# A change to a kernel

A Trainium2 kernel in raw Bass. Each change is traced through the code before it is run; then its result is given, and at the end why.

## The inputs

From the reference program:

~~~python
kernel_name = 'mk_lm_tower_d1_tok_ids256_r4_1cde92'
~~~

The reference program's inputs, by name, type and shape:

~~~text
x: int32 [64, 128]
L0_tok_freq_bands: float32 [32]
L0_tok_w1: float32 [64, 128]
L0_tok_b1: float32 [128]
L0_tok_gamma: float32 [128]
L0_tok_beta: float32 [128]
L0_tok_w2: float32 [128, 64]
L0_tok_b2: float32 [64]
L0_attn_in_proj_w: float32 [644, 64]
L0_attn_conv_w: float32 [384, 1, 4]
L0_attn_conv_b: float32 [384]
L0_attn_dt_bias: float32 [4]
L0_attn_A_log: float32 [4]
L0_attn_D: float32 [4]
L0_attn_norm_w: float32 [256]
L0_attn_out_proj_w: float32 [64, 256]
L0_ffn_Wg: float32 [8, 64]
L0_ffn_bg: float32 [8]
L0_ffn_W1: float32 [8, 256, 64]
L0_ffn_b1: float32 [8, 256]
L0_ffn_W2: float32 [8, 64, 256]
L0_ffn_b2: float32 [8, 64]
~~~

## The kernel

This version passes the check below. Parts that the changes do not touch are left out, as marked.

~~~python
from contextlib import ExitStack
import numpy as np
import concourse.bass as bass
from concourse import mybir
F32 = mybir.dt.float32
F16 = mybir.dt.float16
I32 = mybir.dt.int32
U32 = mybir.dt.uint32
ALU = mybir.AluOpType
ACT = mybir.ActivationFunctionType
AX = mybir.AxisListType
NSEQ, T = 64, 128
D, HID = 64, 128
NF = 32
DI, NH, HD, NS, KW = 256, 4, 64, 64, 4
NXBC = DI + 2 * NS
NIN = DI + NXBC + NH
E, EH = 8, 256
GB = 4
NG = NSEQ // GB
GT = GB * T
NK = 3 * NF + 1
PAD = 3
SW = PAD + T + 1
NQ = 2 * E
LN_EPS = 1e-5
WSCALE = 256.0
MASKED = -1e30
NCH = 4
NP = E // 2
def constants():
# ... lines 32 to 36 left out
    dft[:, 0] = np.tile(cos, (1, 3))
    dft[:, 1] = np.tile(-sin, (1, 3))
# ... lines 39 to 44 left out
    upto = (s[:, None] <= s[None, :])
    return {
# ... lines 47 to 51 left out
        "iota": np.tile(np.arange(E, dtype=np.float32), (128, 1)),
    }
def build(nc, inp, out):
    with ExitStack() as ctx:
        def sb(name, shape, dt=F32):
            return ctx.enter_context(nc.sbuf_tensor(name, shape, dt))
        def sem(name):
            return ctx.enter_context(nc.semaphore(name))
        bank = [ctx.enter_context(nc.psum_tensor(f"bank{i}", [128, 512], F32)) for i in range(8)]
        ident = sb("ident", [128, 128])
        mask = sb("mask", [128, T])
        upto = sb("upto", [128, T])
# ... lines 64 to 81 left out
        dtbias = sb("dtbias", [128, NH])
        aneg = sb("aneg", [128, NH])
# ... lines 84 to 111 left out
        cs = sb("cs", [128, NSEQ * NH])
# ... lines 113 to 124 left out
        csT = sb("csT", [128, 2, T])
        cs_dram = nc.dram_tensor("cs_dram", [NSEQ * NH, T], F32).ap()
# ... lines 127 to 156 left out
        share_dram = nc.dram_tensor("share_dram", [E, GT], F32).ap()
# ... lines 158 to 170 left out
        sp = [ysq_flat[:, i * NSEQ * NH:(i + 1) * NSEQ * NH] for i in range(3)]
# ... lines 172 to 189 left out
        aexp = sem("aexp")
# ... lines 191 to 210 left out
        dt_copied = sem("dt_copied")
        sp_dve = sem("sp_dve")
        sp_act = sem("sp_act")
        cs_ps = sem("cs_ps")
        cs_ready = sem("cs_ready")
        csT_ps = sem("csT_ps")
        csT_ready = sem("csT_ready")
        cs_saved = sem("cs_saved")
# ... lines 219 to 278 left out
        token_loads = [
            (ident[:, :], inp["ident"]),
            (w2x[:, 0, :], inp["tw2"]), (b2x[:, 0, :], inp["tb2"].partition_broadcast(128)),
            (gamma[:, :], inp["gamma"].rearrange("(p a) -> p a", a=1)),
# ... lines 283 to 289 left out
        big_loads = [
            (dtbias[:, :], inp["dtbias"].partition_broadcast(128)),
            (aneg[:, :], inp["alog"].partition_broadcast(128)),
            (dskip[:, :], inp["dskip"].partition_broadcast(128)),
            (mask[:, :], inp["mask"]), (upto[:, :], inp["upto"]), (iota[:, :], inp["iota"]),
            (pairs[:, :], inp["pairs"]),
            (normw[:, :], inp["normw"].rearrange("(a p) -> p a", a=2)),
# ... lines 297 to 303 left out
        ]
        NIDS, NTOKEN, NMIXER, NBIG = len(ids_loads), len(token_loads), len(mixer_loads), len(big_loads)
        DVE_TURNS = [1, 3, 5, 7, 9]
        def half(q):
            return 2 * (2 * (q // 4) + q % 2) + (q % 4) // 2
        def hid_done(q, f):
            on_act = [t for t in range(NQ) if t not in DVE_TURNS]
            done, turns = (hid_dve, DVE_TURNS) if q in DVE_TURNS else (hid_act, on_act)
            return done, len(turns) * f + (turns.index(q) + 1)
        def live(g):
            return not isinstance(g, int) or 0 <= g < NG
        def at(k, n):
            return isinstance(k, int) and k == n
        def after(g, n):
            return not isinstance(g, int) or g >= n
        def stretch(eng, step, lead, unroll, tail):
            for k in range(lead):
                step(k, k % unroll)
            with eng.Fori(0, (NG - lead) // unroll) as i:
                for s in range(unroll):
                    step(i * unroll + (lead + s), (lead + s) % unroll)
            for k in range(NG, NG + tail):
                step(k, k % unroll)
        T_LEAD, T_TAIL = 6, 5
        L_LEAD, L_TAIL = 4, 3
        @block.sync
        def _(sp_):
            for dst, src in ids_loads:
                sp_.dma_start(dst, src, allow_slow_non_contiguous=True).then_inc(ids_loaded, 16)
            for dst, src in token_loads:
                sp_.dma_start(dst, src, allow_slow_non_contiguous=True).then_inc(token_loaded, 16)
            for dst, src in mixer_loads:
                sp_.dma_start(dst, src, allow_slow_non_contiguous=True).then_inc(mixer_loaded, 16)
            sp_.wait_ge(bias_zeroed, 1)
            sp_.dma_start(bias_row[D - 1:D, :], inp["convb"].rearrange("(a c) -> a c", a=1)) \
               .then_inc(bias_loaded, 16)
            sp_.wait_ge(csT_ready, 1)
            sp_.dma_start(cs_dram.rearrange("(a p) t -> p a t", a=2), csT[:, :, :]).then_inc(cs_saved, 16)
            sp_.wait_ge(cs_saved, 16)
            def step(k, slot):
                m, f, r = k, k - 2, k - 4
                if live(m):
                    if after(m, 1):
                        sp_.wait_ge(exponent_ready, m * GB)
                    sp_.dma_start(csb[:, :, :], cs_dram[bass.ts(m, GB * NH), :].partition_broadcast(128)) \
                       .then_inc(csb_loaded, 16)
                if live(r):
                    sp_.wait_ge(res_ready, r + 1)
                    sp_.dma_start(out[bass.ts(r, GB)].rearrange("b t d -> t b d"), res[:, :, :]) \
                       .then_inc(stored, 16)
                if live(f):
                    sp_.wait_ge(combT_ready, f + 1)
                    if after(f, 1):
                        sp_.wait_ge(share_loaded, 32 * f)
                    sp_.dma_start(share_dram, combT[:, :]).then_inc(share_saved, 16)
                    if after(f, 1):
                        sp_.wait_ge(prod_ready, NP * f)
                    sp_.wait_ge(share_saved, 16 * f + 16)
                    for e in range(2):
                        sp_.dma_start(share[e * D:(e + 1) * D, :, :],
                                      share_dram.rearrange("(p e) t -> e p t", e=2)[e].partition_broadcast(D)) \
                           .then_inc(share_loaded, 16)
            stretch(sp_, step, L_LEAD, 1, L_TAIL + 1)
            sp_.wait_ge(stored, 16 * NG)
        @block.gpsimd
        def _(pool):
# ... lines 370 to 379 left out
            def inverse(c):
                cols = bass.ts(c, NSEQ // NCH)
                pool.tensor_tensor(inv[:, cols], m2[:, cols], mhalf_w[:, cols], ALU.pow).then_inc(inv_ready, 1)
            inverse(0)
            def step(k, slot):
                w, f, c = k, k - 1, k - 3
                ws, fs, cs_ = slot, (slot - 1) % 2, (slot - 1) % 2
                if live(w):
                    if isinstance(w, int):
                        pool.wait_ge(coef_ready, w // (NG // NCH) + 1)
                    if after(w, 2):
                        pool.wait_ge(h_ps, w - 1)
                    pool.tensor_tensor(wsc[:, ws], w1c[:, None, :].to_broadcast([NK, GB, HID]),
                                       coef[:, bass.ts(w, GB), None].to_broadcast([NK, GB, HID]),
                                       ALU.mult).then_inc(wsc_ready, 1)
                if isinstance(k, int) and k < NCH - 1:
                    inverse(k + 1)
                if live(f):
                    pool.wait_ge(var1_ready, f + 1)
                    if after(f, 2):
                        pool.wait_ge(hn_ready, f - 1)
                    pool.tensor_tensor(rstd1[:, fs], var1[:, fs], mhalf[:, :], ALU.pow).then_inc(rstd1_ready, 1)
                if live(c):
                    pool.wait_ge(h1_ready, c + 1)
                    if after(c, 2):
                        pool.wait_ge(ssq2_ready, c - 1)
                    pool.tensor_tensor(csq[:, cs_], h[:, c, :, 1, :], h[:, c, :, 1, :], ALU.mult) \
                        .then_inc(csq_ready, 1)
                if live(c):
                    pool.wait_ge(var2_ready, c + 1)
                    if after(c, 2):
                        pool.wait_ge(u_ready, c - 1)
                    pool.tensor_tensor(rstd2[:, cs_], var2[:, cs_], mhalf[:, :], ALU.pow).then_inc(rstd2_ready, 1)
                if at(k, 3):
                    pool.wait_ge(bigloaded, 16 * NBIG)
                    pool.tensor_tensor(dskip_eye[:, :, :], ident[:, None, :].to_broadcast([128, NH, T]),
                                       dskip[:, :, None].to_broadcast([128, NH, T]), ALU.mult).then_inc(skip_ready, 1)
                    pool.memset(ones[:, :], 1.0).then_inc(poolset, 1)
                    pool.memset(euler[:, :], float(np.e)).then_inc(poolc, 1)
                    pool.wait_ge(scaled, 2)
                    pool.tensor_tensor(ew1_lo[:, :], ew1[:, :], ew1_hi[:, :], ALU.subtract) \
                        .then_inc(expert_weights, 1)
            stretch(pool, step, T_LEAD, 2, T_TAIL)
            def lstep(k, slot):
                m, o, f, r = k, k - 1, k - 2, k - 3
                def skip(b):
                    if live(m):
                        pool.wait_ge(mix_ready, GB * m + (b + 1))
                        pool.tensor_tensor(dec[:, b], dec[:, b], dskip_eye[:, :, :], ALU.add).then_inc(skip_ready, 1)
                def add_pair(p):
                    if live(f):
                        pool.wait_ge(prod_ready, NP * f + (p + 1))
                        if p > 1:
                            pool.wait_ge(acc_sum, (NP - 1) * f + (p - 1))
                        pool.tensor_tensor(prod[:, 0, :], prod[:, 0, :], prod[:, p, :], ALU.add) \
                            .then_inc(acc_sum, 1)
                if live(r):
                    pool.wait_ge(prod_ready, NP * r + NP)
                    pool.wait_ge(acc_sum, (NP - 1) * r + (NP - 2))
                    if after(r, 1):
                        pool.wait_ge(out_ps, r)
                    pool.tensor_tensor(acc[:, :], prod[:, 0, :], prod[:, NP - 1, :], ALU.add).then_inc(acc_sum, 1)
                if live(f):
                    pool.wait_ge(gap_ready, f + 1)
                    pool.tensor_tensor(egap[:, :], euler[:, :], gap[:, :], ALU.pow).then_inc(egap_ready, 1)
                if live(o):
                    pool.wait_ge(ysq_ready, o + 1)
                    if after(o, 1):
                        pool.wait_ge(yssq_ps, o)
                    pool.tensor_tensor(ysum[:, :], ysq[:, 0, :], ysq[:, 1, :], ALU.add).then_inc(ysum_ready, 1)
                if live(o):
                    pool.wait_ge(yvar_ready, o + 1)
                    pool.tensor_tensor(yrstd[:, :], yvar[:, :], mhalf[:, :], ALU.pow).then_inc(yrstd_ready, 1)
                skip(0)
                skip(1)
                skip(2)
                if live(o):
                    pool.wait_ge(h2_ready, o + 1)
                    pool.tensor_tensor(hsq2[:, :, :], h[:, o, :, 1, :], h[:, o, :, 1, :], ALU.mult) \
                        .then_inc(hsq2_ready, 1)
                skip(3)
                if live(o):
                    pool.wait_ge(var3_ready, o + 1)
                    pool.tensor_tensor(rstd3[:, :], var3[:, :], mhalf[:, :], ALU.pow).then_inc(rstd3_ready, 1)
                add_pair(1)
                add_pair(2)
            stretch(pool, lstep, L_LEAD, 1, L_TAIL)
        @block.scalar
        def _(act):
            for dst, src in big_loads:
                act.dma_start(dst, src, allow_slow_non_contiguous=True).then_inc(bigloaded, 16)
            act.wait_ge(token_loaded, 16 * NTOKEN)
            def step(k, slot):
                f, b, d = k - 1, k - 2, k - 4
                fs, bs = (slot - 1) % 2, slot
                if live(f):
                    act.wait_ge(h_ps, f + 1)
                    if after(f, 2):
                        act.wait_ge(var1_ready, f - 1)
                    for j in range(GB):
                        ins = act.activation(hsq[:, fs, j, :], bank[fs][:, j * T:(j + 1) * T], ACT.Square,
                                             accum_out=ssq1[:, fs, j:j + 1])
                    ins.then_inc(ssq1_ready, 1)
                if live(d):
                    act.wait_ge(uT_ps, d + 1)
                    act.wait_ge(utset, 2)
                    uT = bank[5][:, :].rearrange("p (b t) -> p b t", b=GB)
                    act.activation(ut_pair[D:128, bass.ts(d, GB), PAD + 1:PAD + T + 1], uT[D:128], ACT.Copy) \
                       .then_inc(uhi_ready, 1)
                    act.activation(ut_parts[0:D, bass.ts(d, GB), PAD:PAD + T], uT[0:D], ACT.Copy) \
                       .then_inc(uhi_ready, 1)
                if live(b):
                    act.wait_ge(hnT_ps, b + 1)
                    if after(b, 2):
                        act.wait_ge(h1_ps, b - 1)
                    act.activation(gel[:, bs, :], bank[2 + bs][:, :], ACT.Gelu, bias=beta[:, :],
                                   scale=gamma[:, :]).then_inc(gel_ready, 1)
                if live(d):
                    act.wait_ge(uhi_ready, 2 * d + 2)
                    act.activation(ut_pair[0:D, bass.ts(d, GB), PAD:PAD + T],
                                   ut_parts[0:D, bass.ts(d, GB), PAD:PAD + T], ACT.Copy).then_inc(pair_ready, 1)
                if at(k, 2):
                    act.wait_ge(bigloaded, 16 * NBIG)
                    act.activation(ew1[:, :], ew1[:, :], ACT.Copy, scale=WSCALE).then_inc(scaled, 1)
                    act.wait_ge(scaled, 1)
                    act.activation(ew1_hi[:, :], ew1[:, :], ACT.Copy).then_inc(scaled, 1)
            stretch(act, step, T_LEAD, 2, T_TAIL)
            act.activation(aneg[:, :], aneg[:, :], ACT.Exp).then_inc(aexp, 1)
            act.wait_ge(sp_dve, 1)
            act.activation(sp[1][:, :], sp[1][:, :], ACT.Exp).then_inc(sp_act, 1)
            act.wait_ge(sp_dve, 2)
            act.activation(sp[0][:, :], sp[2][:, :], ACT.Ln).then_inc(sp_act, 1)
            def lstep(k, slot):
                m, o, f = k, k - 1, k - 2
                def relu(q):
                    if live(f):
                        act.wait_ge(hid_ps, NQ * f + (q + 1))
                        if q >= 4 or after(f, 1):
                            act.wait_ge(down_done, NQ * f + (q - 3))
                        act.activation(hid[:, q % 4, :], bank[4 + q % 2][:, :], ACT.Relu,
                                       bias=eb1[:, half(q):half(q) + 1]) \
                           .then_inc(hid_act, 1)
                def silu_x(i):
                    if i == 0 and after(m, 2):
                        act.wait_ge(y_ps, 2 * m - 2)
                    act.wait_ge(x_ps, 2 * m + (i + 1))
                    act.activation(xs[:, slot, 2 * i:2 * i + 2].rearrange("p b h d -> p (b h d)"), bank[2 * i][:, :],
                                   ACT.Silu, scale=1.0 / WSCALE).then_inc(xs_ready, 1)
                def silu_z(i):
                    act.wait_ge(z_ps, 2 * m + (i + 1))
                    if i == 0 and after(m, 1):
                        act.wait_ge(yg_ready, 2 * m)
                    act.activation(zs[:, i, :], bank[3 - i][:, :], ACT.Silu, scale=1.0 / WSCALE) \
                       .then_inc(zs_ready, 1)
                def decay(b):
                    if live(m):
                        act.wait_ge(exponent_ready, GB * m + (b + 1))
                        act.activation(dec[:, b], dec[:, b], ACT.Exp).then_inc(decay_ready, 1)
                if live(m):
                    silu_x(0)
# ... lines 540 to 577 left out
        def _(dve):
            count = [0]
            def link(ins):
                count[0] += 1
                ins.then_inc(dvec, 1)
                dve.wait_ge(dvec, count[0])
# ... lines 584 to 598 left out
            def coefficients(c):
                cols = bass.ts(c, NSEQ // NCH)
                dve.wait_ge(inv_ready, c + 1)
                link(dve.tensor_tensor(im2[0:NF, cols], m2[0:NF, cols], zero[0:NF, cols], ALU.subtract))
                link(dve.scalar_tensor_tensor(coef[0:NF, cols], im2[0:NF, cols], freq[:, :], inv[0:NF, cols],
                                              ALU.mult, ALU.mult))
                link(dve.tensor_tensor(coef[NF:2 * NF, cols], im[NF:2 * NF, cols], inv[NF:2 * NF, cols], ALU.mult))
                link(dve.tensor_tensor(re[2 * NF:, cols], re[2 * NF:, cols], inv[2 * NF:, cols], ALU.mult))
                dve.tensor_tensor(coef[2 * NF:3 * NF, cols], re[2 * NF:, cols], zero[2 * NF:, cols], ALU.add) \
                   .then_inc(coef_ready, 1)
# ... lines 609 to 616 left out
            def input_weights():
                dve.wait_ge(mixer_loaded, 16 * NMIXER)
                link(dve.tensor_tensor(win[:, :], win[:, :], wlast[:, :], ALU.subtract))
                link(dve.tensor_scalar(win[:, :], win[:, :], WSCALE, None, ALU.mult))
                dve.wait_ge(poolset, 2)
                for d0, s0, n in ((0, 0, DI), (DI, DI + NXBC, NH)):
                    link(dve.tensor_copy(wz_hi[:, d0:d0 + n], win[:, s0:s0 + n]))
                    link(dve.tensor_tensor(wz_lo[0:D, d0:d0 + n], win[0:D, s0:s0 + n], wz_hi[0:D, d0:d0 + n],
                                           ALU.subtract))
                dve.sem_inc(dt_weights, 1)
            def conv_weights(j):
                tap = taps[:, KW - 1 - j, :]
                link(dve.tensor_tensor(tap, win[:, DI:DI + NXBC], tap, ALU.mult))
                if j == 0:
                    dve.wait_ge(bias_loaded, 16)
                    link(dve.scalar_tensor_tensor(tap, bias_row[:, :], WSCALE, tap, ALU.mult, ALU.add))
                link(dve.tensor_copy(wc_hi[:, j, :], tap))
                rows = slice(0, D) if j % 2 == 0 else slice(D, 128)
                link(dve.tensor_tensor(wc_lo[rows, j // 2, :], tap[rows], wc_hi[rows, j, :], ALU.subtract))
                dve.sem_inc(mix_weights, 1)
            def late_weights():
                dve.wait_ge(bigloaded, 16 * NBIG)
                for a in range(2):
                    link(dve.tensor_scalar(wo[:, a, 0, :], wo[:, a, 0, :], normw[:, a:a + 1], None, ALU.mult))
                    link(dve.tensor_reduce(rowsum[:, 0:1], wo[:, a, 0, :], AX.X, ALU.add))
                    link(dve.tensor_scalar(rowsum[:, 1:2], rowsum[:, 0:1], -1.0 / D, None, ALU.mult))
                    link(dve.tensor_scalar(wo[:, a, 1, :], wo[:, a, 0, :], rowsum[:, 1:2], None, ALU.add))
                link(dve.tensor_scalar(wg[:, :], wg[:, :], WSCALE, None, ALU.mult))
                link(dve.tensor_copy(wg_hi[:, :], wg[:, :]))
                link(dve.tensor_tensor(wg_lo[:, :], wg[:, :], wg_hi[:, :], ALU.subtract))
                link(dve.tensor_scalar(eb1[:, :], eb1[:, :], WSCALE, None, ALU.mult))
                link(dve.tensor_scalar(ew2[:, :, :], ew2[:, :, :], 1.0 / WSCALE, None, ALU.mult))
                dve.sem_inc(expert_weights, 1)
            def step(k, slot):
                f, b, c, d, e = k - 1, k - 2, k - 3, k - 4, k - 5
                fs, bs, cs_, ds_ = (slot - 1) % 2, slot, (slot - 1) % 2, slot
                if live(b):
                    dve.wait_ge(rstd1_ready, b + 1)
                    if after(b, 2):
                        dve.wait_ge(hnT_ps, b - 1)
                    dve.tensor_tensor(hn[:, bs], bank[bs][:, :].rearrange("p (b c) -> p b c", b=GB),
                                      rstd1[:, bs, :, None].to_broadcast([128, GB, HID]),
                                      ALU.mult).then_inc(hn_ready, 1)
                if live(f):
                    dve.wait_ge(ssq1_ready, f + 1)
                    dve.tensor_scalar(var1[:, fs], ssq1[:, fs], 1.0 / HID, LN_EPS, ALU.mult, ALU.add) \
                       .then_inc(var1_ready, 1)
                if live(d):
                    dve.wait_ge(rstd2_ready, d + 1)
                    if after(d, 2):
                        dve.wait_ge(uT_ps, d - 1)
                    dve.tensor_tensor(udup[:, ds_, :, :, 0:D - 1],
                                      h[:, d, :, 1, None, 0:D - 1].to_broadcast([128, GB, 2, D - 1]),
                                      rstd2[:, ds_, :, None, None].to_broadcast([128, GB, 2, D - 1]),
                                      ALU.mult).then_inc(u_ready, 1)
                if live(e):
                    dve.wait_ge(dt_ps, e + 1)
                    dve.tensor_scalar(dt[:, bass.ts(e, GB * NH)], bank[6][:, 0:GB * NH], 1.0 / WSCALE, None,
                                      ALU.mult).then_inc(dt_copied, 1)
                if live(c):
                    dve.wait_ge(h1_ps, c + 1)
                    dve.tensor_tensor(h[:, c], bank[4][:, :].rearrange("p (b i d) -> p b i d", b=GB, i=2),
                                      b2x[:, None, :, :].to_broadcast([128, GB, 2, D]), ALU.add) \
                       .then_inc(h1_ready, 1)
                if live(d):
                    uT = bank[5][:, :].rearrange("p (b t) -> p b t", b=GB)
                    dve.wait_ge(uhi_ready, 2 * d + 1)
                    dve.tensor_tensor(ut_parts[D:128, bass.ts(d, GB), PAD:PAD + T], uT[D:128],
                                      ut_pair[D:128, bass.ts(d, GB), PAD + 1:PAD + T + 1], ALU.subtract) \
                       .then_inc(ulo_ready, 1)
                if live(c):
                    dve.wait_ge(csq_ready, c + 1)
                    dve.tensor_reduce(ssq2[:, cs_], csq[:, cs_], AX.X, ALU.add).then_inc(ssq2_ready, 1)
                    dve.wait_ge(ssq2_ready, c + 1)
                    dve.tensor_scalar(var2[:, cs_], ssq2[:, cs_], 1.0 / D, LN_EPS, ALU.mult, ALU.add) \
                       .then_inc(var2_ready, 1)
                if isinstance(k, int) and k < NCH - 1:
                    coefficients(k + 1)
                if at(k, 1):
                    input_weights()
                if isinstance(k, int) and 2 <= k < 2 + KW:
                    conv_weights(k - 2)
            stretch(dve, step, T_LEAD, 2, T_TAIL)
            dve.wait_ge(dt_copied, NG)
            dve.wait_ge(aexp, 1)
            link(dve.tensor_scalar(aneg[:, :], aneg[:, :], -1.0, None, ALU.mult))
            v = dt[:, :].rearrange("p (b h) -> p b h", h=NH)
            link(dve.tensor_tensor(v, v, dtbias[:, None, :].to_broadcast([128, NSEQ, NH]), ALU.add))
            dve.scalar_tensor_tensor(sp[1][:, :], dt[:, :], -1.0, dt[:, :], ALU.mult, ALU.min).then_inc(sp_dve, 1)
            dve.wait_ge(sp_act, 1)
            dve.tensor_scalar(sp[2][:, :], sp[1][:, :], 1.0, None, ALU.add).then_inc(sp_dve, 1)
            dve.wait_ge(sp_act, 2)
            w, e_, lnw = sp[2], sp[1], sp[0]
            link(dve.tensor_scalar(csT[:, :, :].rearrange("p a t -> p (a t)"), w[:, :], 1.0, None, ALU.is_equal))
            one = csT[:, :, :].rearrange("p a t -> p (a t)")
            link(dve.tensor_tensor(lnw[:, :], lnw[:, :], one, ALU.add))
            link(dve.tensor_tensor(lnw[:, :], lnw[:, :], e_[:, :], ALU.mult))
            link(dve.scalar_tensor_tensor(w[:, :], w[:, :], -1.0, one, ALU.add, ALU.add))
            link(dve.reciprocal(e_[:, :], w[:, :]))
            link(dve.tensor_tensor(lnw[:, :], lnw[:, :], e_[:, :], ALU.mult))
            link(dve.scalar_tensor_tensor(dt[:, :], dt[:, :], 0.0, lnw[:, :], ALU.max, ALU.add))
            link(dve.tensor_tensor(sp[1][:, :].rearrange("p (b h) -> p b h", h=NH), v,
                                   aneg[:, None, :].to_broadcast([128, NSEQ, NH]), ALU.mult))
            dve.sem_inc(sp_dve, 1)
            dve.wait_ge(cs_ps, 1)
            dve.tensor_copy(cs[:, :], bank[6][:, 0:NSEQ * NH]).then_inc(cs_ready, 1)
            dve.wait_ge(csT_ps, 1)
            dve.tensor_copy(csT[:, :, :].rearrange("p a t -> p (a t)"), bank[7][:, 0:2 * T]).then_inc(csT_ready, 1)
            late_weights()
            def lstep(k, slot):
                m, o, f, r = k, k - 1, k - 2, k - 3
                def relu(q):
                    if live(f):
                        dve.wait_ge(hid_ps, NQ * f + (q + 1))
                        if q >= 4 or after(f, 1):
                            dve.wait_ge(down_done, NQ * f + (q - 3))
                        dve.tensor_scalar(hid[:, q % 4, :], bank[4 + q % 2][:, :], eb1[:, half(q):half(q) + 1], 0.0,
                                          ALU.add, ALU.max).then_inc(hid_dve, 1)
                def weigh(p, f):
                    if live(f):
                        dve.wait_ge(down_done, NQ * f + (4 * p + 4))
                        if p == 0 and after(f, 1):
                            dve.wait_ge(acc_sum, (NP - 1) * f)
                        dve.wait_ge(share_loaded, 32 * f + 32)
                        dve.scalar_tensor_tensor(prod[:, p, :], bank[6 + p % 2][:, :], eb2[:, p:p + 1],
                                                 share[:, p, :], ALU.add, ALU.mult).then_inc(prod_ready, 1)
                def exponents(b):
                    if live(m):
                        if b == 0:
                            dve.wait_ge(csb_loaded, 16 * m + 16)
                            if after(m, 1):
                                dve.wait_ge(y_ps, 2 * m)
                        for i in range(NH):
                            col = (b * NH + i)
                            ins = dve.scalar_tensor_tensor(dec[:, b, i, :], csb[:, col, :],
                                                           cs[:, bass.ds(m * (GB * NH) + col, 1)], mask[:, :],
                                                           ALU.subtract, ALU.min)
                        ins.then_inc(exponent_ready, 1)
                def mix(b):
                    if live(m):
                        if b == 0:
                            dve.wait_ge(g_ps, m + 1)
                        dve.wait_ge(decay_ready, GB * m + (b + 1))
                        for i in range(NH):
                            ins = dve.scalar_tensor_tensor(dec[:, b, i, :], dec[:, b, i, :],
                                                           dt[:, bass.ds(m * (GB * NH) + (b * NH + i), 1)],
                                                           bank[1][:, b * T:(b + 1) * T], ALU.mult, ALU.mult)
                        ins.then_inc(mix_ready, 1)
                def gate_y(i):
                    if live(m):
                        dve.wait_ge(y_ps, 2 * m + (i + 1))
                        dve.wait_ge(zs_ready, 2 * m + 2)
                        if i == 0 and after(m, 1):
                            dve.wait_ge(o_ps, m)
                        dve.tensor_tensor(yg[:, i, :], bank[2 + i][:, :], zs[:, i, :], ALU.mult) \
                           .then_inc(yg_ready, 1)
# ... lines 773 to 800 left out
                if live(f):
# ... lines 802 to 805 left out
                    dve.wait_ge(gate_sum, 2 * f + 1)
                    dve.reciprocal(prob[:, 0, :], gsum[:, :]).then_inc(gate_sum, 1)
                    dve.wait_ge(gate_sum, 2 * f + 2)
                    dve.tensor_tensor(prob[:, 1, :], egap[:, :], prob[:, 0, :], ALU.mult).then_inc(gate, 1)
# ... lines 810 to 871 left out
        def _(pe):
# ... lines 873 to 877 left out
            pe.wait_ge(token_loaded, 16 * NTOKEN)
            def step(k, slot):
                f, b, c, d, e = k - 1, k - 2, k - 3, k - 4, k - 5
                fs, bs, cs_, ds_ = (slot - 1) % 2, slot, (slot - 1) % 2, slot
                if live(f):
                    pe.wait_ge(wsc_ready, f + 1)
                    if after(f, 2):
                        pe.wait_ge(hn_ready, f - 1)
                        pe.wait_ge(ssq1_ready, f - 1)
                    pe.matmul(bank[fs][:, :], shift[:, :], wsc[:, fs].rearrange("p b c -> p (b c)"),
                              start=True, stop=True).then_inc(h_ps, 1)
                if live(e):
                    if at(e, 0):
                        pe.wait_ge(dt_weights, 1)
                    pe.wait_ge(ulo_ready, e + 1)
                    pe.wait_ge(uhi_ready, 2 * e + 2)
                    if after(e, 1):
                        pe.wait_ge(dt_copied, e)
                    for j in range(GB):
                        for n, w_ in enumerate((wz_hi, wz_lo)):
                            ins = pe.matmul(bank[6][:, j * NH:(j + 1) * NH], ut_parts[:, e * GB + j, PAD:PAD + T],
                                            w_[:, DI:DI + NH], start=(n == 0), stop=(n == 1))
                    ins.then_inc(dt_ps, 1)
                if live(c):
                    if at(c, 0):
                        pe.wait_ge(tok_weights, 1)
                    pe.wait_ge(gel_ready, c + 1)
                    if after(c, 1):
                        pe.wait_ge(h1_ready, c)
                    for j in range(GB):
                        ins = pe.matmul(bank[4][:, j * 2 * D:(j + 1) * 2 * D], gel[:, cs_, j * T:(j + 1) * T],
                                        w2x[:, :, :].rearrange("p i d -> p (i d)"), start=True, stop=True)
                    ins.then_inc(h1_ps, 1)
                if live(d):
                    if at(d, 0):
                        pe.wait_ge(const_rows, 1)
                    pe.wait_ge(u_ready, d + 1)
                    if after(d, 1):
                        pe.wait_ge(ulo_ready, d)
                        pe.wait_ge(uhi_ready, 2 * d)
                    for j in range(GB):
                        ins = pe.transpose(bank[5][:, j * T:(j + 1) * T],
                                           udup[:, ds_, j].rearrange("p i d -> p (i d)"), ident[:, :])
                    ins.then_inc(uT_ps, 1)
                if live(b):
                    pe.wait_ge(hn_ready, b + 1)
                    if after(b, 2):
                        pe.wait_ge(gel_ready, b - 1)
                    for j in range(GB):
                        ins = pe.transpose(bank[2 + bs][:, j * T:(j + 1) * T], hn[:, bs, j, :], ident[:, :])
                    ins.then_inc(hnT_ps, 1)
            stretch(pe, step, T_LEAD, 2, T_TAIL)
            pe.wait_ge(mix_weights, KW)
            pe.wait_ge(pair_ready, NG)
            def running_sums():
                pe.wait_ge(dt_copied, NG)
                pe.wait_ge(sp_dve, 3)
                pe.matmul(bank[6][:, 0:NSEQ * NH], upto[:, :], sp[1][:, :], start=True, stop=True) \
                  .then_inc(cs_ps, 1)
                pe.wait_ge(cs_ready, 1)
                for a in range(2):
                    ins = pe.transpose(bank[7][:, a * T:(a + 1) * T], cs[:, a * 128:(a + 1) * 128], ident[:, :])
                ins.then_inc(csT_ps, 1)
            conv_parts = [(ut_parts, PAD - j, wc_hi[:, j, :]) for j in range(KW)] + \
                         [(ut_pair, PAD - 2 * j, wc_lo[:, j, :]) for j in range(KW // 2)]
            def lstep(k, slot):
                m, o, f, r = k, k - 1, k - 2, k - 3
                def project_x(i):
                    if i == 0 and after(m, 4):
                        pe.wait_ge(res_ready, m - 3)
                    elif i == 0 and after(m, 2):
                        pe.wait_ge(hadd_ready, m - 1)
                    elif i == 0 and after(m, 1):
                        pe.wait_ge(bc_ready, 2 * m)
                    if i == 1 and live(o):
                        pe.wait_ge(yg_ready, 2 * o + 1)
                    for j in range(2):
                        seq = m * GB + (2 * i + j)
# ... lines 956 to 959 left out
                def project_z(i):
                    if i == 0 and live(o):
                        pe.wait_ge(yg_ready, 2 * o + 2)
                    if i == 1:
                        pe.wait_ge(xs_ready, 2 * m + 2)
                    for n, w_ in enumerate((wz_hi, wz_lo)):
                        ins = pe.matmul(bank[3 - i][:, :], w_[:, i * 128:(i + 1) * 128],
                                        ut_parts[:, bass.ts(m, GB), PAD:PAD + T], start=(n == 0), stop=(n == 1))
                    ins.then_inc(z_ps, 1)
                def project_bc():
                    pe.wait_ge(xs_ready, 2 * m + 1)
                    for n, (u, c0, w_) in enumerate(conv_parts):
                        ins = pe.matmul(bank[0][:, :], w_[:, DI:NXBC], u[:, bass.ts(m, GB), c0:c0 + T],
                                        start=(n == 0), stop=(n == len(conv_parts) - 1))
                    ins.then_inc(bc_ps, 1)
                def up(q):
                    if q == 0:
                        pe.wait_ge(u2lo_ready, f + 1)
                    if q >= 2:
                        pe.wait_ge(*hid_done(q - 2, f))
                    elif after(f, 1):
                        pe.wait_ge(*hid_done(NQ + q - 2, f - 1))
                    for n, w_ in enumerate((ew1_hi, ew1_lo)):
                        ins = pe.matmul(bank[4 + q % 2][:, :], w_[:, half(q) * 128:(half(q) + 1) * 128], u2T[:, :],
                                        start=(n == 0), stop=(n == 1))
                    ins.then_inc(hid_ps, 1)
                def down(q):
                    p, e, j = q // 4, q % 2, (q % 4) // 2
                    pe.wait_ge(*hid_done(q, f))
                    if q % 4 == 0 and (p >= 2 or after(f, 1)):
                        pe.wait_ge(prod_ready, NP * f + (p - 1))
                    pe.matmul(bank[6 + p % 2][e * D:(e + 1) * D, :], ew2[:, half(q), :], hid[:, q % 4, :],
                              start=(j == 0), stop=(j == 1)).then_inc(down_done, 1)
# ... lines 993 to 1014 left out
                for n in range(NQ // 2):
# ... lines 1016 to 1023 left out
                    if n == 1 and live(f):
                        pe.wait_ge(gate, 7 * f + 7)
                        for j in range(GB):
                            ins = pe.transpose(bank[1][0:E, j * T:(j + 1) * T], comb[:, j, :], ident[:, :])
                        ins.then_inc(combT_ps, 1)
                    if n == 2 and live(m):
                        project_z(1)
                    if n == 3 and live(m):
# ... lines 1032 to 1036 left out
                        for j in range(GB):
                            ins = pe.matmul(bank[1][:, j * T:(j + 1) * T], bT[:, j * T:(j + 1) * T],
                                            cT[:, j * T:(j + 1) * T], start=True, stop=True)
                        ins.then_inc(g_ps, 1)
                    if n == 3 and live(o):
# ... lines 1042 to 1046 left out
                        for j in range(GB):
                            ins = pe.matmul(bank[2][:, j:j + 1], ysum[:, j * T:(j + 1) * T], ones[:, :],
                                            start=True, stop=True)
                        ins.then_inc(yssq_ps, 1)
                    if n == 3 and live(o):
                        if live(m):
                            pe.wait_ge(bc_ready, 2 * m + 2)
                        elif after(o, 3):
                            pe.wait_ge(res_ready, o - 2)
                        for j in range(GB):
                            for i in range(2):
                                ins = pe.matmul(bank[0][:, j * 2 * D:(j + 1) * 2 * D], yg[:, i, j * T:(j + 1) * T],
                                                wo[:, i].rearrange("p i d -> p (i d)"), start=(i == 0), stop=(i == 1))
                        ins.then_inc(o_ps, 1)
                    if n == 4 and at(k, 0):
                        running_sums()
                    if n == 6 and live(r):
                        pe.wait_ge(acc_sum, (NP - 1) * (r + 1))
                        if live(o):
                            pe.wait_ge(hadd_ready, o + 1)
                        elif after(r, 1):
                            pe.wait_ge(res_ready, r)
                        for j in range(GB):
                            ins = pe.matmul(bank[0][:, j * D:(j + 1) * D], acc[:, j * T:(j + 1) * T], pairs[:, :],
                                            start=True, stop=True)
                        ins.then_inc(out_ps, 1)
                if live(f):
                    down(NQ - 2)
                    down(NQ - 1)
                if live(m):
                    pe.wait_ge(zs_ready, 2 * m + 2)
                    if live(o):
                        pe.wait_ge(yvar_ready, o + 1)
                    for i in range(2):
                        for j in range(GB):
                            if i == 0:
                                pe.wait_ge(skip_ready, GB * m + (j + 2))
                            for hh in range(2):
                                ins = pe.matmul(bank[2 + i][hh * HD:(hh + 1) * HD, j * T:(j + 1) * T],
                                                xs[:, slot, j, 2 * i + hh, :], dec[:, j, 2 * i + hh, :],
                                                start=True, stop=True)
                        ins.then_inc(y_ps, 1)
            stretch(pe, lstep, L_LEAD, 2, L_TAIL)
CONSTS = constants()
def kernel(**a):
    from concourse import bacc
    from concourse.bass_utils import run_bass_kernel_spmd
    def lay(x):
        return np.ascontiguousarray(np.asarray(x))
    arrays = {
        "ids": lay(np.asarray(a["x"]).T),
# ... lines 1098 to 1101 left out
        "convT": lay(np.asarray(a["L0_attn_conv_w"])[:, 0, :].T), "convb": lay(a["L0_attn_conv_b"]),
        "dtbias": lay(a["L0_attn_dt_bias"]), "alog": lay(a["L0_attn_A_log"]), "dskip": lay(a["L0_attn_D"]),
        "normw": lay(a["L0_attn_norm_w"]), "woT": lay(np.asarray(a["L0_attn_out_proj_w"]).T),
        "wgT": lay(np.asarray(a["L0_ffn_Wg"]).T), "bg": lay(a["L0_ffn_bg"]),
# ... lines 1106 to 1112 left out
    inp = {n: nc.dram_tensor(f"in_{n}", list(x.shape), mybir.dt.from_np(x.dtype), kind="ExternalInput").ap()
           for n, x in arrays.items()}
    out = nc.dram_tensor("out_tower", [NSEQ, T, D], F32, kind="ExternalOutput").ap()
# ... lines 1116 to 1119 left out
~~~

## The check

Each version is built for the chip and then run in the instruction-level simulator with its race detector on. The run must end, and the outputs must be finite and agree with the reference within bounds. A version can fail by a data race, a semaphore race, a deadlock, NaN or inf, wrong values, a read of memory that it has not written, or a refusal by the build. The simulator fills memory that was never written with NaN and refuses most reads of bytes that still belong to an earlier tile. The race detector takes semaphore waits and drains, with what follows from them, as order. Queue order serves between TensorE's matmuls and transposes, except in the row-tile case below; on another engine it does not order a compute instruction's write after an earlier compute instruction's read, whatever the distance. It also counts as data races, when nothing orders them, two engines on one PSUM bank and 32-partition quadrant, reads included; two matmuls from different row tiles of one tiling mode into one bank and quadrant; and two Pool instructions in which different Q7 cores both read or both write the same 16 partitions, the cores being counted from each operand's start partition. A wait on an engine's compute instruction covers its earlier compute instructions. Most reads of SBUF or PSUM bytes last written under another tensor's name are refused, padding included.

## Change 1, to the kernel above

~~~diff
--- before.py
+++ after.py
@@ -316,7 +316,7 @@
             return isinstance(k, int) and k == n
         def after(g, n):
             return not isinstance(g, int) or g >= n
-        def stretch(eng, step, lead, unroll, tail):
+        def stretch(eng, step, lead, unroll, tail, extra={}):
             for k in range(lead):
                 step(k, k % unroll)
             with eng.Fori(0, (NG - lead) // unroll) as i:
@@ -324,6 +324,10 @@
                     step(i * unroll + (lead + s), (lead + s) % unroll)
             for k in range(NG, NG + tail):
                 step(k, k % unroll)
+                if k in extra:
+                    extra[k]()
+        def half_cols(a):
+            return slice(a * NSEQ * NH // 2, (a + 1) * NSEQ * NH // 2)
         T_LEAD, T_TAIL = 6, 5
         L_LEAD, L_TAIL = 4, 3
         @block.sync
@@ -337,11 +341,15 @@
             sp_.wait_ge(bias_zeroed, 1)
             sp_.dma_start(bias_row[D - 1:D, :], inp["convb"].rearrange("(a c) -> a c", a=1)) \
                .then_inc(bias_loaded, 16)
-            sp_.wait_ge(csT_ready, 1)
-            sp_.dma_start(cs_dram.rearrange("(a p) t -> p a t", a=2), csT[:, :, :]).then_inc(cs_saved, 16)
-            sp_.wait_ge(cs_saved, 16)
+            def save_sums(a):
+                sp_.wait_ge(csT_ready, a + 1)
+                sp_.dma_start(cs_dram[a * 128:(a + 1) * 128, :], csT[:, a, :]).then_inc(cs_saved, 16)
+                sp_.wait_ge(cs_saved, 16 * (a + 1))
+            save_sums(0)
             def step(k, slot):
                 m, f, r = k, k - 2, k - 4
+                if at(k, 1):
+                    save_sums(1)
                 if live(m):
                     if after(m, 1):
                         sp_.wait_ge(exponent_ready, m * GB)
@@ -503,12 +511,17 @@
                     act.activation(ew1[:, :], ew1[:, :], ACT.Copy, scale=WSCALE).then_inc(scaled, 1)
                     act.wait_ge(scaled, 1)
                     act.activation(ew1_hi[:, :], ew1[:, :], ACT.Copy).then_inc(scaled, 1)
-            stretch(act, step, T_LEAD, 2, T_TAIL)
-            act.activation(aneg[:, :], aneg[:, :], ACT.Exp).then_inc(aexp, 1)
-            act.wait_ge(sp_dve, 1)
-            act.activation(sp[1][:, :], sp[1][:, :], ACT.Exp).then_inc(sp_act, 1)
-            act.wait_ge(sp_dve, 2)
-            act.activation(sp[0][:, :], sp[2][:, :], ACT.Ln).then_inc(sp_act, 1)
+            def soft_exp(a):
+                if a == 0:
+                    act.activation(aneg[:, :], aneg[:, :], ACT.Exp).then_inc(aexp, 1)
+                act.wait_ge(sp_dve, 3 * a + 1)
+                act.activation(sp[1][:, half_cols(a)], sp[1][:, half_cols(a)], ACT.Exp).then_inc(sp_act, 1)
+            def soft_ln(a):
+                act.wait_ge(sp_dve, 3 * a + 2)
+                act.activation(sp[0][:, half_cols(a)], sp[2][:, half_cols(a)], ACT.Ln).then_inc(sp_act, 1)
+            stretch(act, step, T_LEAD, 2, T_TAIL, {NG + 2: lambda: soft_exp(0), NG + 3: lambda: soft_ln(0)})
+            soft_exp(1)
+            soft_ln(1)
             def lstep(k, slot):
                 m, o, f = k, k - 1, k - 2
                 def relu(q):
@@ -696,32 +709,46 @@
                     input_weights()
                 if isinstance(k, int) and 2 <= k < 2 + KW:
                     conv_weights(k - 2)
-            stretch(dve, step, T_LEAD, 2, T_TAIL)
-            dve.wait_ge(dt_copied, NG)
-            dve.wait_ge(aexp, 1)
-            link(dve.tensor_scalar(aneg[:, :], aneg[:, :], -1.0, None, ALU.mult))
-            v = dt[:, :].rearrange("p (b h) -> p b h", h=NH)
-            link(dve.tensor_tensor(v, v, dtbias[:, None, :].to_broadcast([128, NSEQ, NH]), ALU.add))
-            dve.scalar_tensor_tensor(sp[1][:, :], dt[:, :], -1.0, dt[:, :], ALU.mult, ALU.min).then_inc(sp_dve, 1)
-            dve.wait_ge(sp_act, 1)
-            dve.tensor_scalar(sp[2][:, :], sp[1][:, :], 1.0, None, ALU.add).then_inc(sp_dve, 1)
-            dve.wait_ge(sp_act, 2)
-            w, e_, lnw = sp[2], sp[1], sp[0]
-            link(dve.tensor_scalar(csT[:, :, :].rearrange("p a t -> p (a t)"), w[:, :], 1.0, None, ALU.is_equal))
-            one = csT[:, :, :].rearrange("p a t -> p (a t)")
-            link(dve.tensor_tensor(lnw[:, :], lnw[:, :], one, ALU.add))
-            link(dve.tensor_tensor(lnw[:, :], lnw[:, :], e_[:, :], ALU.mult))
-            link(dve.scalar_tensor_tensor(w[:, :], w[:, :], -1.0, one, ALU.add, ALU.add))
-            link(dve.reciprocal(e_[:, :], w[:, :]))
-            link(dve.tensor_tensor(lnw[:, :], lnw[:, :], e_[:, :], ALU.mult))
-            link(dve.scalar_tensor_tensor(dt[:, :], dt[:, :], 0.0, lnw[:, :], ALU.max, ALU.add))
-            link(dve.tensor_tensor(sp[1][:, :].rearrange("p (b h) -> p b h", h=NH), v,
-                                   aneg[:, None, :].to_broadcast([128, NSEQ, NH]), ALU.mult))
-            dve.sem_inc(sp_dve, 1)
-            dve.wait_ge(cs_ps, 1)
-            dve.tensor_copy(cs[:, :], bank[6][:, 0:NSEQ * NH]).then_inc(cs_ready, 1)
-            dve.wait_ge(csT_ps, 1)
-            dve.tensor_copy(csT[:, :, :].rearrange("p a t -> p (a t)"), bank[7][:, 0:2 * T]).then_inc(csT_ready, 1)
+            def soft_start(a):
+                dve.wait_ge(dt_copied, NG // 2 * (a + 1))
+                v = dt[:, half_cols(a)].rearrange("p (b h) -> p b h", h=NH)
+                link(dve.tensor_tensor(v, v, dtbias[:, None, :].to_broadcast([128, NSEQ // 2, NH]), ALU.add))
+                dve.scalar_tensor_tensor(sp[1][:, half_cols(a)], dt[:, half_cols(a)], -1.0, dt[:, half_cols(a)],
+                                         ALU.mult, ALU.min).then_inc(sp_dve, 1)
+                if a == 0:
+                    dve.wait_ge(aexp, 1)
+                    link(dve.tensor_scalar(aneg[:, :], aneg[:, :], -1.0, None, ALU.mult))
+            def soft_middle(a):
+                dve.wait_ge(sp_act, 2 * a + 1)
+                dve.tensor_scalar(sp[2][:, half_cols(a)], sp[1][:, half_cols(a)], 1.0, None, ALU.add) \
+                   .then_inc(sp_dve, 1)
+            def soft_end(a):
+                dve.wait_ge(sp_act, 2 * a + 2)
+                lnw, e_, w = (t[:, half_cols(a)] for t in sp)
+                one = csT[:, a, :]
+                link(dve.tensor_scalar(one, w, 1.0, None, ALU.is_equal))
+                link(dve.tensor_tensor(lnw, lnw, one, ALU.add))
+                link(dve.tensor_tensor(lnw, lnw, e_, ALU.mult))
+                link(dve.scalar_tensor_tensor(w, w, -1.0, one, ALU.add, ALU.add))
+                link(dve.reciprocal(e_, w))
+                link(dve.tensor_tensor(lnw, lnw, e_, ALU.mult))
+                link(dve.scalar_tensor_tensor(dt[:, half_cols(a)], dt[:, half_cols(a)], 0.0, lnw, ALU.max, ALU.add))
+                link(dve.tensor_tensor(e_.rearrange("p (b h) -> p b h", h=NH),
+                                       dt[:, half_cols(a)].rearrange("p (b h) -> p b h", h=NH),
+                                       aneg[:, None, :].to_broadcast([128, NSEQ // 2, NH]), ALU.mult))
+                dve.sem_inc(sp_dve, 1)
+            def take_sums(a):
+                dve.wait_ge(cs_ps, a + 1)
+                dve.tensor_copy(cs[:, half_cols(a)], bank[7][:, 0:128]).then_inc(cs_ready, 1)
+                dve.wait_ge(csT_ps, a + 1)
+                dve.tensor_copy(csT[:, a, :], bank[7][:, 128:256]).then_inc(csT_ready, 1)
+            stretch(dve, step, T_LEAD, 2, T_TAIL, {NG + 1: lambda: soft_start(0), NG + 2: lambda: soft_middle(0),
+                                                   NG + 3: lambda: soft_end(0)})
+            take_sums(0)
+            soft_start(1)
+            soft_middle(1)
+            soft_end(1)
+            take_sums(1)
             late_weights()
             def lstep(k, slot):
                 m, o, f, r = k, k - 1, k - 2, k - 3
@@ -926,18 +953,18 @@
                     for j in range(GB):
                         ins = pe.transpose(bank[2 + bs][:, j * T:(j + 1) * T], hn[:, bs, j, :], ident[:, :])
                     ins.then_inc(hnT_ps, 1)
+            def running_sums(a):
+                pe.wait_ge(sp_dve, 3 * a + 3)
+                if a == 1:
+                    pe.wait_ge(csT_ready, 1)
+                pe.matmul(bank[7][:, 0:128], upto[:, :], sp[1][:, half_cols(a)], start=True, stop=True) \
+                  .then_inc(cs_ps, 1)
+                pe.wait_ge(cs_ready, a + 1)
+                pe.transpose(bank[7][:, 128:256], cs[:, half_cols(a)], ident[:, :]).then_inc(csT_ps, 1)
             stretch(pe, step, T_LEAD, 2, T_TAIL)
+            running_sums(0)
             pe.wait_ge(mix_weights, KW)
             pe.wait_ge(pair_ready, NG)
-            def running_sums():
-                pe.wait_ge(dt_copied, NG)
-                pe.wait_ge(sp_dve, 3)
-                pe.matmul(bank[6][:, 0:NSEQ * NH], upto[:, :], sp[1][:, :], start=True, stop=True) \
-                  .then_inc(cs_ps, 1)
-                pe.wait_ge(cs_ready, 1)
-                for a in range(2):
-                    ins = pe.transpose(bank[7][:, a * T:(a + 1) * T], cs[:, a * 128:(a + 1) * 128], ident[:, :])
-                ins.then_inc(csT_ps, 1)
             conv_parts = [(ut_parts, PAD - j, wc_hi[:, j, :]) for j in range(KW)] + \
                          [(ut_pair, PAD - 2 * j, wc_lo[:, j, :]) for j in range(KW // 2)]
             def lstep(k, slot):
@@ -1059,7 +1086,7 @@
                                                 wo[:, i].rearrange("p i d -> p (i d)"), start=(i == 0), stop=(i == 1))
                         ins.then_inc(o_ps, 1)
                     if n == 4 and at(k, 0):
-                        running_sums()
+                        running_sums(1)
                     if n == 6 and live(r):
                         pe.wait_ge(acc_sum, (NP - 1) * (r + 1))
                         if live(o):
~~~

### Trace

1. The diff, in order.
   - `stretch` gains `extra`, whose callbacks run after `step(k)` in the tail only. `half_cols(a)` gives columns 0..127 or 128..255.
   - SP: `save_sums(a)` stores one half of `csT` to `cs_dram`. Half 0 goes before the loop and half 1 at k = 1. It touches `csT_ready` and `cs_saved`.
   - ACT: `soft_exp(0)` runs after tail step NG+2 and `soft_ln(0)` after NG+3; half 1 follows the stretch. It touches `aexp`, `sp_dve`, `sp_act`, `aneg` and `sp[0..2]`.
   - DVE: `soft_start(0)` runs after step NG+1, `soft_middle(0)` after NG+2 and `soft_end(0)` after NG+3. Then come `take_sums(0)`, half 1 and `take_sums(1)`. It touches `dt`, `dtbias`, `aneg`, `sp`, `csT`, `cs` and bank 7.
   - PE: `running_sums(a)` uses bank 7, columns 0..127 and 128..255. Half 0 follows the stretch and half 1 sits in `lstep` 0, n == 4.

2. Tail indices. NG = 64 // 4 = 16. The lead covers k = 0..5, the Fori has (16 - 6) // 2 = 5 trips of two steps and covers k = 6..15, and the tail covers k = 16..20. So the extras fall after k = 17, 18 and 19 on DVE, and after k = 18 and 19 on ACT. `extra={}` is never mutated, so the shared default is harmless.

3. SP. Is `cs_dram` saved before each broadcast reads it? `csb` for m = 0 reads rows 0..15, inside half 0, after `cs_saved` 16. At k = 1 half 1 is saved and `cs_saved` reaches 32 before m = 1 loads. Each save waits for its full count before the next, so the counts 16 and 32 each have one meaning. The layout matches: before, row a*128 + p took `csT[p, a, :]`, and the new slice does the same. Closed by `sp_.wait_ge(cs_saved, 16 * (a + 1))`.

4. `dtbias`. The old code read it after `dve.wait_ge(aexp, 1)`; the new `soft_start(0)` reads it before that wait. Can the DMA still be in flight? ACT executes `act.wait_ge(bigloaded, 16 * NBIG)` at k = 2. Its later activations increment `ssq1_ready`, and DVE step 16 (f = 15) waits `ssq1_ready` 16. That increment follows the `bigloaded` wait on ACT, so the load is ordered before the read.

5. `dt`. `soft_start(0)` waits `dt_copied` 8 and touches columns 0..127, written for e = 0..7. By the end of step 17 DVE has issued e = 0..12, so the wait can be met. Later copies (e = 13..15) write columns 208..255, which are disjoint.

6. The wait on `aexp` inside `soft_start(0)`. On DVE the order is step(17), then `dve.wait_ge(dt_copied, 8)`, the `link` on `v`, the `sp_dve` increment to 1, and `dve.wait_ge(aexp, 1)`. Step(18) comes only after that wait. On ACT, `aexp` is incremented only in `soft_exp(0)`, placed by `NG + 2: lambda: soft_exp(0)`, that is after ACT's step(18). Does ACT's step(18) need anything from DVE's step(18)?
   - ACT step(18): f = 17 and b = 16 are not live; d = 14 is live. It begins with `act.wait_ge(uT_ps, d + 1)`, which is `uT_ps` >= 15.
   - `uT_ps` gets one increment per live d on PE, at k = d + 4. The fifteenth is PE step(18), d = 14, whose transposes follow `pe.wait_ge(u_ready, d + 1)`, that is `u_ready` >= 15.
   - `u_ready` gets one increment per live d on DVE, at k = d + 4. Steps 4..17 give 14. The fifteenth is in DVE step(18), d = 14.
   - DVE is parked after step(17) on `aexp`.

7. Can any party get past? DVE waits for ACT's `aexp`, ACT waits for PE's `uT_ps` 15, PE waits for DVE's `u_ready` 15, and DVE's step(18) is behind the `aexp` wait in its own stream. Pool only increments `rstd2_ready` and its like, and does not produce `u_ready`. A wait in an engine's stream holds the instructions after it, and the Trainium skill's ScalarE/VectorE queue statement (PSUM page) is strict FIFO, so nothing overtakes. In the old code `aexp` was waited for only after all of DVE's stretch, and hence after `u_ready` 16; moving the wait into the tail opened this cycle. Timing does not enter into it.

8. Would an off-by-one in the callback remove it? `extra[k]()` is called after `step(k, ...)`, and the key on DVE is NG + 1 = 17. On ACT the key is NG + 2 = 18. ACT's `aneg` Exp is the first thing in `soft_exp(0)`, yet it still follows step(18). The cycle stands.

9. The rest, briefly. For a = 0, `soft_exp` waits `sp_dve` 1, `soft_ln` waits 2, and PE waits 3; for a = 1 the values are 4, 5 and 6, and DVE makes them in that order. `sp_act` runs 1, 2, 3, 4. The unpacking `lnw, e_, w` matches `sp[0], sp[1], sp[2]`. `one = csT[:, 1, :]` is disjoint from the half SP stores. Bank 7: the PE matmul for a = 1 waits `csT_ready` 1, so DVE's reads of the first half are finished. DVE reads columns 0..127 only after `cs_ps`, and PE's transpose into the same bank follows `cs_ready`. These close.

10. Other early failures before the stall: the additions executed by then are the `dt` bias add and the `sp[1]` minimum on DVE. `sp[1]` has no other user yet in the printed lines, and both operations are ordinary SBUF ones. No race or NaN is met sooner. The forecast is a hang on every schedule: DVE on `aexp`, ACT on `uT_ps` 15, PE on `u_ready` 15.

Verdict before the run: it deadlocks (chance of passing: 2 in 100).

### Result

The version deadlocked.

~~~text
DeadlockException: Deadlock detected!
simulate(): machine quiescent with 6 timeline(s) still parked — deadlock:
  Core 0: DVE waits for ACT, ACT waits for PE, PE waits for DVE.
  The program has branches, so an instruction said to be still to come may never run.
  Core 0: DVE is stuck at I-1562 (TensorScalarPtr, kernel.py:720): aexp (Sem118) is 0 and must be >= 1. ACT I-713 (Activation, kernel.py:516) would add 1, but comes 5 instructions after I-708, where ACT is stuck.
  Core 0: ACT is stuck at I-708 (EventSemaphore, just before kernel.py:495): uT_ps (Sem134) is 14 and must be >= 15. PE I-2870 (Matmult, kernel.py:946) would add 1, but comes 4 instructions after I-2866, where PE is stuck; 1 more instruction would add to it.
  Core 0: PE is stuck at I-2866 (EventSemaphore, just before kernel.py:946): u_ready (Sem133) is 14 and must be >= 15. DVE I-1566 (TensorTensor, kernel.py:681) would add 1, but comes 2 instructions after I-1562, where DVE is stuck; 1 more instruction would add to it.
  Core 0: SP is stuck at I-72 (DMACopy, kernel.py:346): csT_ready (Sem145) is 0 and must be >= 1. DVE I-1609 (TensorCopy, kernel.py:744) would add 1, but comes 24 instructions after I-1562, where DVE is stuck; 1 more instruction would add to it.
  Core 0: PL is stuck at I-319 (EventSemaphore, just before kernel.py:414): h1_ready (Sem128) is 15 and must be >= 16. DVE I-1570 (TensorTensor, kernel.py:691) would add 1, but comes 4 instructions after I-1562, where DVE is stuck.
~~~

## Trying a fix

Steps 6 and 7 found this: DVE I-1562 on `aexp`, ACT I-708 on `uT_ps` 15, PE I-2866 on `u_ready` 15. The `aneg` negation must follow DVE's step(18) and precede `soft_end(0)`; `soft_middle(0)` suits, since `sp_act` 1 already implies `aexp`.

~~~diff
--- before.py
+++ after.py
@@ -716,11 +716,11 @@
                 dve.scalar_tensor_tensor(sp[1][:, half_cols(a)], dt[:, half_cols(a)], -1.0, dt[:, half_cols(a)],
                                          ALU.mult, ALU.min).then_inc(sp_dve, 1)
-                if a == 0:
-                    dve.wait_ge(aexp, 1)
-                    link(dve.tensor_scalar(aneg[:, :], aneg[:, :], -1.0, None, ALU.mult))
             def soft_middle(a):
                 dve.wait_ge(sp_act, 2 * a + 1)
                 dve.tensor_scalar(sp[2][:, half_cols(a)], sp[1][:, half_cols(a)], 1.0, None, ALU.add) \
                    .then_inc(sp_dve, 1)
+                if a == 0:
+                    dve.wait_ge(aexp, 1)
+                    link(dve.tensor_scalar(aneg[:, :], aneg[:, :], -1.0, None, ALU.mult))
             def soft_end(a):
                 dve.wait_ge(sp_act, 2 * a + 2)
~~~

DVE's step(18) now runs before any wait on `aexp`, so `u_ready` 15 frees PE and then ACT. The wait on `sp_act` 1 needs only ACT's step(18). The pair `sp_act` 2 and `sp_dve` 3 closes likewise after step(19), and `aneg` is negated once, linked, before use. The remaining risk is a second fault in the bank 7 halves or in left-out lines; the printed waits order them. Chance of passing: 87 in 100.

The patched version passed the check.

The run confirms that the machine gets past the stall and that the outputs agree; the patched version was not run on a chip. The patch cures the fault and keeps both halves split, giving up only the negation's place before DVE's step(18). "must follow DVE's step(18) and precede `soft_end(0)`" is too strict: an Exp of `aneg` issued before ACT's step(18), after the `bigloaded` wait, would also break the cycle, and the negation need only precede the last product in `soft_end(0)`.

## Why change 1 failed

A wait holds the later instructions of its own stream, as the code and the message show, so a cycle of waits over several engines never clears. In the first passing kernel `dve.wait_ge(aexp, 1)` followed DVE's whole stretch, after all 16 `u_ready` increments. The cycle does not depend on timing, so a chip would hang too (not run); the Trainium skill's page on debugging hangs lists unsatisfiable semaphore waits as a cause.

The trace in hindsight. Steps 6 and 7 decided it, and they hold. The early read of `dtbias`, the split saves, the `sp_dve` counts and the use of bank 7 all remain unchanged in the patched version, so its pass bears on them too.

To carry over. When a wait is moved earlier in an engine's stream, as here from after a software-pipelined loop into its tail, find what stands ahead of the awaited increment in the producing engine's stream. Then check whether any of it needs, directly or through other engines, an increment that the waiting engine makes only after the moved wait.
